# A change to a kernel

A Trainium2 kernel in Tile for eight cores. Each change is traced through the code before it is run; then its result is given, and at the end why.

## The inputs

From the reference program:

~~~python
kernel_name = 'mk_vit_tower_d1_tok_img768_r4_924ded'
~~~

The reference program's inputs, by name, type and shape, before any split over the cores:

~~~text
x: bfloat16 [8, 3, 128, 128]
L0_tok_gamma: bfloat16 [3840]
L0_tok_beta: bfloat16 [3840]
L0_tok_W: bfloat16 [3840, 192]
L0_tok_b: bfloat16 [192]
L0_attn_W_in: bfloat16 [902, 192]
L0_attn_conv_w: bfloat16 [512, 1, 4]
L0_attn_conv_b: bfloat16 [512]
L0_attn_dt_bias: bfloat16 [6]
L0_attn_A_log: bfloat16 [6]
L0_attn_D_param: bfloat16 [6]
L0_attn_norm_w: bfloat16 [384]
L0_attn_W_out: bfloat16 [192, 384]
L0_ffn_Ws: bfloat16 [192, 9]
L0_ffn_bs: bfloat16 [9]
L0_ffn_W1: bfloat16 [9, 192, 768]
L0_ffn_b1: bfloat16 [9, 768]
L0_ffn_W2: bfloat16 [9, 768, 192]
L0_ffn_b2: bfloat16 [9, 192]
~~~

## The kernel

This version passes the check below.

~~~python
from concourse import mybir, bass
import contextlib
F32 = mybir.dt.float32
BF = mybir.dt.bfloat16
U32 = mybir.dt.uint32
AF = mybir.ActivationFunctionType
OP = mybir.AluOpType
AX = mybir.AxisListType
ET = mybir.EngineType
def input_shard_spec():
    return {"x": (("core_a", "core_b", "hbm"), None, None, None)}
def bc(ap, axis, n):
    a = ap.unsqueeze(axis)
    shape = list(a.shape)
    shape[axis] = n
    return a.broadcast_to(shape)
def kernel(tc, ins, outs):
    nc = tc.nc
    ins = {k: v[tuple([slice(None)] * len(v.shape))] for k, v in ins.items()}
    x = ins["x"]
    out = outs[0][:, :, :]
    EPS = 1e-5
    es = contextlib.ExitStack()
    with es:
        cp = es.enter_context(tc.sbuf_pool(name="const", bufs=1))
        wk = es.enter_context(tc.sbuf_pool(name="work", bufs=1))
        ps = es.enter_context(tc.psum_pool(name="ps", bufs=1))
        es.enter_context(tc.manual_schedule(engines={ET.PE, ET.Activation, ET.SP, ET.DVE, ET.Pool}))
        def sb(shape, dt, name, pool=wk):
            return pool.tile(shape, dt, name=name)
        pa = ps.tile([128, 512], F32, name="pa")
        pb = ps.tile([128, 512], F32, name="pb")
        pc = ps.tile([128, 512], F32, name="pc")
        pd = ps.tile([128, 512], F32, name="pd")
        px_pool = contextlib.ExitStack()
        pxp = px_pool.enter_context(tc.psum_pool(name="pxp", bufs=1))
        pX = pxp.tile([128, 4, 2, 256], F32, name="pX")
        Xa = sb([128, 5, 3, 128], BF, "Xa")
        nc.vector.memset(Xa[0:1, 3].rearrange("p c w -> p (c w)").bitcast(U32), 0)
        nc.vector.memset(Xa[96:128, 4].rearrange("p c w -> p (c w)").bitcast(U32), 0)
        nc.vector.memset(Xa[:, 1, :, 0:1], 0.0)
        nc.vector.memset(Xa[:, 2, :, 127:128], 0.0)
        xh = x[0].rearrange("c h w -> h c w")
        nc.sync.dma_start(out=Xa[:, 0], in_=xh)
        nc.scalar.dma_start(out=Xa[1:128, 3], in_=xh[0:127])
        nc.sync.dma_start(out=Xa[0:127, 4], in_=xh[1:128])
        Wz = sb([128, 3, 192], BF, "Wz", cp)
        Wx = sb([128, 4, 192], BF, "Wx", cp)
        Win = ins["L0_attn_W_in"]
        cw = sb([128, 4, 4], BF, "cw", cp)
        nc.scalar.dma_start(out=cw[:], in_=ins["L0_attn_conv_w"].rearrange("(p j) o k -> p j (o k)", j=4))
        nc.scalar.dma_start(out=Wx[:], in_=Win[384:896, :].rearrange("(p j) m -> p j m", j=4))
        nc.sync.dma_start(out=Wz[:], in_=Win[0:384, :].rearrange("(p j) m -> p j m", j=3))
        Wt = sb([128, 30, 192], BF, "Wt", cp)
        tokW = ins["L0_tok_W"]
        def tokrows(t, width, c0, cn):
            return bass.AP(t.tensor, t.offset + c0, [[30 * width, 8], [240 * width, 16], [1, cn]])
        gb = sb([128, 2, 30], BF, "gb", cp)
        nc.scalar.dma_start(out=gb[:, 0], in_=tokrows(ins["L0_tok_gamma"], 1, 0, 30))
        nc.scalar.dma_start(out=gb[:, 1], in_=tokrows(ins["L0_tok_beta"], 1, 0, 30))
        for g in range(6):
            nc.sync.dma_start(out=Wt[:, g * 5:(g + 1) * 5, :], in_=tokrows(tokW, 192, g * 960, 960))
        Wo = sb([128, 384], BF, "Wo", cp)
        Wo2 = sb([64, 384], BF, "Wo2", cp)
        nc.sync.dma_start(out=Wo[:], in_=ins["L0_attn_W_out"][0:128, :])
        nc.sync.dma_start(out=Wo2[:], in_=ins["L0_attn_W_out"][128:192, :])
        w1a = sb([128, 9, 768], BF, "w1a", cp)
        w1b = sb([65, 9, 768], BF, "w1b", cp)
        w2 = sb([128, 9, 6, 192], BF, "w2", cp)
        W1, W2 = ins["L0_ffn_W1"], ins["L0_ffn_W2"]
        for e0 in range(0, 9, 3):
            nc.sync.dma_start(out=w1a[:, e0:e0 + 3, :], in_=W1[e0:e0 + 3, 0:128, :].rearrange("e d f -> d e f"))
            nc.sync.dma_start(out=w1b[0:64, e0:e0 + 3, :], in_=W1[e0:e0 + 3, 128:192, :].rearrange("e d f -> d e f"))
        for e0, e1 in [(0, 2), (2, 4), (4, 6), (6, 7), (7, 8), (8, 9)]:
            nc.sync.dma_start(out=w2[:, e0:e1], in_=W2[e0:e1].rearrange("e (p j) d -> p e (j d)", j=6))
        zz = sb([128, 512], BF, "zz", cp)
        nc.vector.memset(zz[:].bitcast(U32), 0)
        ident = sb([128, 128], BF, "ident", cp)
        ones = sb([128, 128], BF, "ones", cp)
        nc.vector.memset(ones[:], 1.0)
        def asel(o, i, pattern, base, cm, cmp, fill=0.0):
            nc.gpsimd.affine_select(out=o, in_=i, pattern=pattern, base=base, channel_multiplier=cm, compare_op=cmp, fill=fill)
        def warm(n, N=512, o=None):
            for _ in range(n):
                nc.tensor.matmul((pc if o is None else o)[:, 0:N], lhsT=zz[:, 0:128], rhs=zz[:, 0:N], start=True, stop=True)
        warm(9)
        asel(ident[:], ones[:], [[-1, 128]], 0, 1, OP.is_equal)
        J = sb([128, 32], BF, "J", cp)
        nc.vector.tensor_tensor(J[:], ident[:, 0:32], ident[:, 32:64], OP.add)
        nc.vector.tensor_tensor(J[:], J[:], ident[:, 64:96], OP.add)
        T = sb([128, 2, 240], BF, "T", cp)
        nc.vector.memset(T[:].rearrange("p a m -> p (a m)").bitcast(U32), 0)
        nc.vector.tensor_tensor(T[:, :, 112:128], J[:].rearrange("p (a h) -> p a h", a=2), ident[:, 96:128].rearrange("p (a h) -> p a h", a=2), OP.add)
        mk = sb([128, 2, 8], F32, "mk", cp)
        onef = sb([128, 8], F32, "onef", cp)
        nc.vector.memset(onef[:], 1.0)
        own = mk[:, 1]
        asel(own, onef[:], [[-16, 8]], 0, 1, OP.is_ge)
        asel(own, own, [[16, 8]], 15, -1, OP.is_ge)
        mt = sb([128, 2, 8], F32, "mt", cp)
        asel(mt[:, 0], onef[:], [[-16, 8]], 1, 1, OP.is_ge)
        asel(mt[:, 0], mt[:, 0], [[16, 8]], 14, -1, OP.is_ge)
        asel(mt[:, 1], onef[:], [[-16, 8]], -1, 1, OP.is_ge)
        asel(mt[:, 1], mt[:, 1], [[16, 8]], 16, -1, OP.is_ge)
        dg = sb([128, 16, 128], BF, "dg")
        for hf in range(2):
            asel(dg[:, hf * 8:hf * 8 + 8], bc(cw[:].rearrange("p j k -> p (j k)")[:, hf * 8:hf * 8 + 8], 2, 128), [[0, 8], [-1, 128]], 0, 1, OP.is_equal)
        Wdt = sb([6, 192], BF, "Wdt", cp)
        nc.gpsimd.dma_start(out=Wdt[:], in_=Win[896:902, :])
        WcT0 = sb([128, 4, 512], BF, "WcT0", cp)
        WcT1 = sb([65, 4, 512], BF, "WcT1", cp)
        WzT0 = sb([128, 384], BF, "WzT0", cp)
        WzT1 = sb([65, 384], BF, "WzT1", cp)
        WdtT0 = sb([128, 6], BF, "WdtT0", cp)
        WdtT1 = sb([65, 6], BF, "WdtT1", cp)
        trow = sb([66, 192], BF, "trow", cp)
        nc.vector.memset(trow[64:66, :], 0.0)
        nc.gpsimd.dma_start(out=trow[65:66, :], in_=ins["L0_tok_b"].unsqueeze(0))
        nc.gpsimd.dma_start(out=WcT1[64:65, 3, :], in_=ins["L0_attn_conv_b"].unsqueeze(0))
        nc.gpsimd.dma_start(out=WdtT1[64:65, :], in_=ins["L0_attn_dt_bias"].unsqueeze(0))
        Alog = sb([64, 6], BF, "Alog", cp)
        nc.gpsimd.dma_start(out=Alog[:], in_=ins["L0_attn_A_log"].partition_broadcast(64))
        Dp = sb([64, 6], BF, "Dp", cp)
        nc.gpsimd.dma_start(out=Dp[:], in_=ins["L0_attn_D_param"].partition_broadcast(64))
        nw = sb([128, 3], BF, "nw", cp)
        nc.gpsimd.dma_start(out=nw[:], in_=ins["L0_attn_norm_w"].rearrange("(j p) -> p j", p=128))
        U = sb([64, 64], BF, "U", cp)
        asel(U[:], ones[0:64, 0:64], [[1, 64]], 0, -1, OP.is_ge)
        Ls = sb([64, 64], BF, "Ls", cp)
        asel(Ls[:], ones[0:64, 0:64], [[-1, 64]], 0, 1, OP.is_gt)
        Ws0 = sb([128, 9], BF, "Ws0", cp)
        Ws1 = sb([65, 9], BF, "Ws1", cp)
        nc.gpsimd.dma_start(out=Ws0[:], in_=ins["L0_ffn_Ws"][0:128, :])
        nc.gpsimd.dma_start(out=Ws1[0:64, :], in_=ins["L0_ffn_Ws"][128:192, :])
        nc.gpsimd.dma_start(out=Ws1[64:65, :], in_=ins["L0_ffn_bs"].unsqueeze(0))
        b2 = sb([9, 192], BF, "b2", cp)
        nc.gpsimd.dma_start(out=b2[:], in_=ins["L0_ffn_b2"])
        nc.gpsimd.dma_start(out=w1b[64:65, :, :], in_=ins["L0_ffn_b1"].unsqueeze(0))
        iota9 = sb([64, 9], F32, "iota9", cp)
        nc.gpsimd.iota(iota9[:], [[1, 9]], base=0, channel_multiplier=0, allow_small_or_imprecise_dtypes=True)
        onec = sb([128, 1], F32, "onec", cp)
        nc.vector.memset(onec[:], 1.0)
        mhalf = sb([64, 1], F32, "mhalf", cp)
        nc.vector.memset(mhalf[:], -0.5)
        st = sb([64, 66], BF, "st")
        nc.vector.memset(st[:], 0.0)
        nc.scalar.preload_act_table_set("natural_log_exp_and_others")
        Xq = sb([128, 3, 128], F32, "Xq")
        nc.vector.tensor_copy(Xa[:, 1, :, 1:128], Xa[:, 0, :, 0:127])
        nc.vector.tensor_copy(Xa[:, 2, :, 0:127], Xa[:, 0, :, 1:128])
        nc.scalar.activation(Xq[:], Xa[:, 0], AF.Square)
        base = Xa[0:32, 0, 0, 0:1]
        ps0 = base.ap[0][0]
        for a in range(2):
            for q in range(8):
                for g in range(4):
                    bb = Xa[32 * g:32 * g + 32, 0, 0, 0:1]
                    mov = bass.AP(bb.tensor, bb.offset + 2 * q, [[ps0, 32], [128, 15], [1, 2], [16, 8]])
                    nc.tensor.matmul(pX[:, g, a, 0:240], lhsT=T[32 * g:32 * g + 32, a, 112 - 16 * q:240 - 16 * q], rhs=mov, start=(q == 0), stop=(q == 7), tile_position=(32 * g, 0))
        nc.vector.tensor_tensor(mt[:, 0], mt[:, 0], mt[:, 1], OP.add)
        nc.vector.scalar_tensor_tensor(mk[:, 0], own, 3.0, mt[:, 0], OP.mult, OP.add)
        AFt = sb([128, 2, 2, 8], F32, "AFt")
        bs = sb([128, 2, 9, 2], F32, "bs")
        bd = sb([128, 2, 9], F32, "bd")
        Lk = sb([128, 2, 2, 8, 8], F32, "Lk")
        nc.vector.memset(bs[:], 0.0)
        for d, src in enumerate([Xa[:, 0], Xq[:]]):
            nc.vector.tensor_reduce(AFt[:, d, 0], src.rearrange("p c (w k) -> p w c k", k=16), axis=AX.XY, op=OP.add)
            nc.vector.tensor_reduce(bs[:, d, 1:9, 0], src[:, :, 15:128:16].rearrange("p c j -> p j c"), axis=AX.X, op=OP.add)
            nc.vector.tensor_reduce(bs[:, d, 0:8, 1], src[:, :, 0:128:16].rearrange("p c j -> p j c"), axis=AX.X, op=OP.add)
            nc.vector.tensor_tensor(bd[:, d], bs[:, d, :, 0], bs[:, d, :, 1], OP.subtract)
            nc.vector.tensor_tensor(AFt[:, d, 1], bd[:, d, 0:8], bd[:, d, 1:9], OP.subtract)
            nc.vector.tensor_tensor(Lk[:, d], bc(AFt[:, d], 2, 8), bc(mk[:], 3, 8), OP.mult)
        xT = sb([128, 30, 66], BF, "xT")
        nc.gpsimd.tensor_copy(xT[:, :, 64:66], gb[:].rearrange("p t k -> p k t"))
        pXv = pX[:].rearrange("p g a c -> p (g a) c")[:, :, 0:240].rearrange("p r (k b w) -> p b k r w", b=2, w=8)
        def evac_v(b, k0, k1):
            o = xT[:, b * 15 + k0:b * 15 + k1, 0:64].rearrange("p k (r w) -> p k r w", w=8)
            nc.vector.tensor_tensor(o, pXv[:, b, k0:k1], bc(bc(gb[:, 0, b * 15 + k0:b * 15 + k1], 2, 8), 3, 8), OP.mult)
        P66 = pb[0:66, 0:192]
        P = pb[0:64, 0:192]
        def pmm(c):
            for k in range(c * 5, c * 5 + 5):
                nc.tensor.matmul(P66, lhsT=xT[:, k, :], rhs=Wt[:, k, :], start=(k == 0), stop=(k == 29))
        def wprep(j):
            for k in range(4):
                nc.tensor.matmul(pc[:, k * 128:(k + 1) * 128], lhsT=Wx[:, j, 0:128], rhs=dg[:, j * 4 + k, :], start=True, stop=True)
            for k in range(4):
                nc.tensor.matmul(pd[0:64, k * 128:(k + 1) * 128], lhsT=Wx[:, j, 128:192], rhs=dg[:, j * 4 + k, :], start=True, stop=True)
        def wevac(j, e0, e1):
            e0(WcT0[:, :, j:512:4], pc[:].rearrange("p (k c) -> p k c", k=4))
            e1(WcT1[0:64, :, j:512:4], pd[0:64, :].rearrange("p (k c) -> p k c", k=4))
        pS = pa[0:64, 0:2]
        for d in range(2):
            for f in range(2):
                nc.tensor.matmul(pa[0:64, d:d + 1], lhsT=Lk[:, d, f].rearrange("p a b -> p (a b)"), rhs=onec[:], start=(f == 0), stop=(f == 1))
        ms = sb([64, 2], F32, "ms")
        nmu = sb([64, 1], F32, "nmu")
        var0 = sb([64, 1], F32, "var0")
        lnv = sb([64, 1], F32, "lnv")
        rstd0 = sb([64, 1], F32, "rstd0")
        ev0 = sb([64, 1], F32, "ev0")
        for c in range(6):
            evac_v(c // 3, (c % 3) * 5, (c % 3) * 5 + 5)
        wprep(0)
        pmm(0)
        wevac(0, nc.scalar.copy, nc.scalar.copy)
        wprep(1)
        pmm(1)
        wevac(1, nc.scalar.copy, nc.scalar.copy)
        nc.vector.tensor_scalar(ms[:], pS, 1.0 / 3840, None, OP.mult)
        nc.vector.tensor_scalar(nmu[:], ms[:, 0:1], -1.0, None, OP.mult)
        nc.vector.scalar_tensor_tensor(var0[:], ms[:, 0:1], nmu[:], ms[:, 1:2], OP.mult, OP.add)
        nc.vector.tensor_scalar(var0[:], var0[:], EPS, None, OP.add)
        wprep(2)
        pmm(2)
        pmm(3)
        nc.scalar.activation(lnv[:], var0[:], AF.Ln)
        nc.scalar.activation(st[:, 65:66], lnv[:], AF.Exp, scale=0.5)
        nc.scalar.activation(rstd0[:], lnv[:], AF.Exp, scale=-0.5)
        nc.vector.tensor_copy(st[:, 64:65], nmu[:])
        nc.vector.tensor_scalar(ev0[:], var0[:], EPS, None, OP.mult)
        wevac(2, nc.scalar.copy, nc.vector.tensor_copy)
        pst = pa[0:66, 16:48].bitcast(BF)
        nc.tensor.transpose(pst, st[:], ident[0:64, 0:64])
        stT = sb([66, 64], BF, "stT")
        nc.vector.tensor_copy(stT[64:66, :], pst[64:66, :])
        wprep(3)
        wevac(3, nc.scalar.copy, nc.vector.tensor_copy)
        pmm(4)
        pmm(5)
        gbw = sb([66, 192], BF, "gbw")
        hP = sb([64, 192], F32, "hP")
        nc.vector.tensor_tensor(gbw[64:66, :], pb[64:66, 0:192], trow[64:66, :], OP.add)
        nc.scalar.copy(hP[:], P)
        pC = pa[0:64, 256:448]
        nc.tensor.matmul(pC, lhsT=stT[64:66, :], rhs=gbw[64:66, :], start=True, stop=True)
        nc.vector.tensor_tensor(hP[:], hP[:], pC, OP.add)
        pzt = pc[:].bitcast(BF)
        for j in range(3):
            nc.tensor.transpose(pzt[:, j * 128:(j + 1) * 128], Wz[:, j, 0:128], ident[:])
            nc.tensor.transpose(pzt[0:64, 384 + j * 128:384 + (j + 1) * 128], Wz[:, j, 128:192], ident[:])
        nc.tensor.transpose(pzt[:, 768:774], Wdt[:, 0:128], ident[0:6, 0:6])
        nc.tensor.transpose(pzt[0:64, 776:782], Wdt[:, 128:192], ident[0:6, 0:6])
        px_pool.close()
        ps2 = es.enter_context(tc.psum_pool(name="ps2", bufs=1))
        put = ps2.tile([128, 2, 64], BF, name="put")
        junk = ps2.tile([128, 512], F32, name="junk")
        pe_ = ps2.tile([128, 512], F32, name="pe_")
        pf_ = ps2.tile([128, 512], F32, name="pf_")
        bn = sb([64, 6], F32, "bn")
        mv = sb([64, 2], F32, "mv")
        nc.vector.bn_stats(bn[:], hP[:])
        nc.vector.bn_aggr(mv[:], bn[:])
        l1 = sb([64, 1], F32, "l1")
        r1 = sb([64, 1], F32, "r1")
        nc.scalar.activation(l1[:], mv[:, 1:2], AF.Ln, bias=ev0[:])
        nc.scalar.activation(r1[:], l1[:], AF.Exp, scale=-0.5)
        pot = pd[:].bitcast(BF)
        for j in range(3):
            nc.tensor.transpose(pot[:, j * 192:j * 192 + 128], Wo[:, j * 128:(j + 1) * 128], ident[:])
            nc.tensor.transpose(pot[:, j * 192 + 128:j * 192 + 192], Wo2[:, j * 128:(j + 1) * 128], ident[0:64, 0:64])
        warm(4, 256, junk)
        u = sb([64, 192], BF, "u")
        nc.vector.tensor_copy(WdtT0[:], pzt[:, 768:774])
        nc.vector.tensor_copy(WdtT1[0:64, :], pzt[0:64, 776:782])
        nc.vector.tensor_scalar(u[:], hP[:], mv[:, 0:1], r1[:], OP.subtract, OP.mult)
        expA = sb([64, 6], F32, "expA")
        nc.scalar.activation(expA[:], Alog[:], AF.Exp)
        nc.scalar.copy(WzT0[:].rearrange("m (p j) -> m j p", j=3), pzt[:, 0:384].rearrange("m (j p) -> m j p", j=3))
        nc.vector.tensor_copy(WzT1[0:64, :].rearrange("m (p j) -> m j p", j=3), pzt[0:64, 384:768].rearrange("m (j p) -> m j p", j=3))
        nwf = sb([128, 3], F32, "nwf", cp)
        nc.gpsimd.tensor_scalar(nwf[:], nw[:], 0.5, None, OP.mult)
        WoT = sb([128, 3, 192], BF, "WoT", cp)
        uT0 = sb([128, 67], BF, "uT0")
        uT1 = sb([65, 67], BF, "uT1")
        nc.gpsimd.memset(uT0[:, 0:3], 0.0)
        nc.gpsimd.memset(uT1[0:64, 0:3], 0.0)
        nc.gpsimd.memset(uT1[64:65, :], 1.0)
        nc.gpsimd.memset(WcT1[64:65, 0:3, :], 0.0)
        nc.gpsimd.memset(WzT1[64:65, :], 0.0)
        vT0 = sb([128, 64], BF, "vT0")
        vT1 = sb([65, 64], BF, "vT1")
        nc.gpsimd.memset(vT1[64:65, :], 1.0)
        Uq = sb([64, 64], F32, "Uq", cp)
        nc.gpsimd.tensor_scalar(Uq[:], U[:], 0.25, None, OP.mult)
        Dh = sb([64, 6], BF, "Dh", cp)
        nc.gpsimd.tensor_scalar(Dh[:], Dp[:], 0.5, None, OP.mult)
        DI = sb([64, 6, 64], BF, "DI", cp)
        asel(DI[:], bc(Dh[:], 2, 64), [[0, 6], [-1, 64]], 0, 1, OP.is_equal)
        nc.tensor.transpose(put[:, 0, :], u[:, 0:128], ident[0:64, 0:64])
        nc.tensor.transpose(put[0:64, 1, :], u[:, 128:192], ident[0:64, 0:64])
        nc.vector.tensor_copy(uT0[:, 3:67], put[:, 0, :])
        nc.scalar.copy(uT1[0:64, 3:67], put[0:64, 1, :])
        h0 = sb([64, 192], F32, "h0")
        nc.gpsimd.tensor_scalar(h0[:], hP[:], rstd0[:], None, OP.mult)
        U0 = uT0[:, 3:67]
        U1 = uT1[:, 3:67]
        pdt = pa[0:64, 0:6]
        nc.tensor.matmul(pdt, lhsT=U0, rhs=WdtT0[:], start=True, stop=False)
        nc.tensor.matmul(pdt, lhsT=U1, rhs=WdtT1[:], start=False, stop=True)
        pBC = pc[0:64, 0:128].rearrange("p (a t) -> p a t", a=2)
        for a in range(2):
            for k in range(4):
                nc.tensor.matmul(pBC[:, a], lhsT=WcT0[:, k, 384 + a * 64:448 + a * 64], rhs=uT0[:, k:k + 64], start=(k == 0), stop=False)
                nc.tensor.matmul(pBC[:, a], lhsT=WcT1[:, k, 384 + a * 64:448 + a * 64], rhs=uT1[:, k:k + 64], start=False, stop=(k == 3))
        px = pe_[0:64, 0:384]
        for k in range(4):
            nc.tensor.matmul(px, lhsT=uT0[:, k:k + 64], rhs=WcT0[:, k, 0:384], start=(k == 0), stop=False)
            nc.tensor.matmul(px, lhsT=uT1[:, k:k + 64], rhs=WcT1[:, k, 0:384], start=False, stop=(k == 3))
        pz = pb[:, 256:448]
        for j in range(3):
            nc.tensor.matmul(pb[:, 256 + j * 64:320 + j * 64], lhsT=WzT0[:, j * 128:(j + 1) * 128], rhs=U0, start=True, stop=False)
            nc.tensor.matmul(pb[:, 256 + j * 64:320 + j * 64], lhsT=WzT1[:, j * 128:(j + 1) * 128], rhs=U1, start=False, stop=True)
        sp = sb([64, 6], F32, "sp")
        nc.vector.tensor_scalar(sp[:], pdt, 40.0, None, OP.min)
        spe = sb([64, 6], F32, "spe")
        nc.scalar.activation(spe[:], sp[:], AF.Exp)
        spl = sb([64, 6], F32, "spl")
        nc.scalar.activation(spl[:], spe[:], AF.Ln, bias=1.0)
        nc.scalar.preload_act_table_set("exp_and_others")
        dt = sb([64, 6], F32, "dt")
        nc.vector.tensor_tensor(dt[:], pdt, spl[:], OP.max)
        dA = sb([64, 6], F32, "dA")
        nc.vector.scalar_tensor_tensor(dA[:], dt[:], -1.0, expA[:], OP.mult, OP.mult)
        rA = sb([64, 6, 64], BF, "rA")
        nc.vector.tensor_tensor(rA[:], bc(dA[:], 2, 64), bc(U[:], 1, 6), OP.mult)
        dth = sb([64, 6], F32, "dth")
        nc.vector.tensor_scalar(dth[:], dt[:], 0.5, None, OP.mult)
        pseg = pa[0:64, 128:512]
        nc.tensor.matmul(pseg, lhsT=Ls[:], rhs=rA[:].rearrange("p h l -> p (h l)"), start=True, stop=True)
        nc.vector.tensor_tensor(WoT[:], pot[:, 0:576].rearrange("p (j d) -> p j d", j=3), bc(nwf[:], 2, 192), OP.mult)
        tBC = sb([64, 2, 64], F32, "tBC")
        nc.scalar.activation(tBC[:], pBC, AF.Tanh, scale=0.5)
        BC = sb([64, 2, 64], BF, "BC")
        nc.vector.scalar_tensor_tensor(BC[:], tBC[:], 1.0, pBC, OP.add, OP.mult)
        tx = sb([64, 384], F32, "tx")
        nc.scalar.activation(tx[:], px, AF.Tanh, scale=0.5)
        E = sb([64, 6, 64], BF, "E")
        nc.scalar.activation(E[:].rearrange("p h l -> p (h l)"), pseg, AF.Exp)
        tz = sb([128, 192], F32, "tz")
        nc.scalar.activation(tz[:], pz, AF.Tanh, scale=0.5)
        nc.scalar.preload_act_table_set("gelu_and_others")
        pG = pc[0:64, 128:192]
        nc.tensor.matmul(pG, lhsT=BC[:, 0, :], rhs=BC[:, 1, :], start=True, stop=True)
        xs = sb([64, 6, 64], BF, "xs")
        nc.vector.scalar_tensor_tensor(xs[:].rearrange("p h c -> p (h c)"), tx[:], 1.0, px, OP.add, OP.mult)
        Gm = sb([64, 64], BF, "Gm")
        nc.vector.tensor_tensor(Gm[:], pG, Uq[:], OP.mult)
        xdt = sb([64, 6, 64], BF, "xdt")
        nc.gpsimd.tensor_tensor(xdt[:], xs[:], bc(dth[:], 2, 64), OP.mult)
        M = sb([64, 6, 64], BF, "M")
        nc.vector.tensor_tensor(M[:], E[:], bc(Gm[:], 1, 6), OP.mult)
        sz = sb([128, 192], BF, "sz")
        nc.vector.scalar_tensor_tensor(sz[:], tz[:], 1.0, pz, OP.add, OP.mult)
        py = pc[:, 256:448]
        for h in range(6):
            o = pc[(h % 2) * 64:(h % 2) * 64 + 64, 256 + (h // 2) * 64:320 + (h // 2) * 64]
            nc.tensor.matmul(o, lhsT=xs[:, h, :], rhs=DI[:, h, :], start=True, stop=False)
            nc.tensor.matmul(o, lhsT=xdt[:, h, :], rhs=M[:, h, :], start=False, stop=True)
        gT = sb([128, 3, 64], BF, "gT")
        nc.vector.tensor_tensor(gT[:].rearrange("p j t -> p (j t)"), py, sz[:], OP.mult)
        sq = sb([128, 3, 64], BF, "sq")
        nc.scalar.activation(sq[:], gT[:], AF.Square)
        pO = pe_[0:64, 0:192]
        for j in range(3):
            nc.tensor.matmul(pO, lhsT=gT[:, j, :], rhs=WoT[:, j, :], start=(j == 0), stop=(j == 2))
        pq = pa[0:64, 8:9]
        for j in range(3):
            nc.tensor.matmul(pq, lhsT=sq[:, j, :], rhs=ones[:, 0:1], start=(j == 0), stop=(j == 2))
        vq = sb([64, 1], F32, "vq")
        nc.vector.tensor_scalar(vq[:], pq, 0.25 / 384, EPS, OP.mult, OP.add)
        rq = sb([64, 1], F32, "rq")
        nc.gpsimd.tensor_tensor(rq[:], vq[:], mhalf[:], OP.pow)
        h1 = sb([64, 192], F32, "h1")
        nc.vector.scalar_tensor_tensor(h1[:], pO, rq[:], h0[:], OP.mult, OP.add)
        bn2 = sb([64, 6], F32, "bn2")
        mv2 = sb([64, 2], F32, "mv2")
        nc.vector.bn_stats(bn2[:], h1[:])
        nc.vector.bn_aggr(mv2[:], bn2[:])
        ve2 = sb([64, 1], F32, "ve2")
        nc.vector.tensor_scalar(ve2[:], mv2[:, 1:2], EPS, None, OP.add)
        r2 = sb([64, 1], F32, "r2")
        nc.gpsimd.tensor_tensor(r2[:], ve2[:], mhalf[:], OP.pow)
        v = sb([64, 192], BF, "v")
        nc.vector.tensor_scalar(v[:], h1[:], mv2[:, 0:1], r2[:], OP.subtract, OP.mult)
        warm(14, 256, junk)
        nc.tensor.transpose(put[:, 0, :], v[:, 0:128], ident[0:64, 0:64])
        nc.tensor.transpose(put[0:64, 1, :], v[:, 128:192], ident[0:64, 0:64])
        nc.vector.tensor_copy(vT0[:], put[:, 0, :])
        nc.scalar.copy(vT1[0:64, :], put[0:64, 1, :])
        phs = [pc, pd, pe_, pf_]
        hTs = [sb([128, 448], BF, f"hT{i}") for i in range(4)]
        for t in hTs:
            nc.gpsimd.memset(t[:, 384:448], 0.0)
        def w1mm(e):
            ph = phs[e % 4]
            for j in range(6):
                nc.tensor.matmul(ph[:, j * 64:(j + 1) * 64], lhsT=w1a[:, e, j:768:6], rhs=vT0[:], start=True, stop=False)
                nc.tensor.matmul(ph[:, j * 64:(j + 1) * 64], lhsT=w1b[:, e, j:768:6], rhs=vT1[:], start=False, stop=True)
        def gelu(e):
            nc.scalar.activation(hTs[e % 4][:, 0:384], phs[e % 4][:, 0:384], AF.Gelu)
        pl = pa[0:64, 0:9]
        nc.tensor.matmul(pl, lhsT=vT0[:], rhs=Ws0[:], start=True, stop=False)
        nc.tensor.matmul(pl, lhsT=vT1[:], rhs=Ws1[:], start=False, stop=True)
        w1mm(0)
        w1mm(1)
        lg = sb([64, 9], F32, "lg")
        nc.vector.tensor_copy(lg[:], pl)
        m8 = sb([64, 8], F32, "m8")
        nc.vector.max(m8[:], lg[:])
        hm = sb([64, 1], F32, "hm")
        nc.vector.tensor_scalar(hm[:], m8[:, 0:1], -0.5, None, OP.mult)
        ix = sb([64, 8], U32, "ix")
        nc.vector.max_index(ix[:], m8[:], lg[:])
        gelu(0)
        th = sb([64, 9], F32, "th")
        nc.scalar.activation(th[:], lg[:], AF.Tanh, scale=0.5, bias=hm[:])
        gelu(1)
        w1mm(2)
        w1mm(3)
        gelu(2)
        gelu(3)
        ixf = sb([64, 1], F32, "ixf")
        nc.vector.tensor_copy(ixf[:], ix[:, 0:1])
        den = sb([64, 9], F32, "den")
        nc.vector.tensor_scalar(den[:], th[:], -1.0, 1.0, OP.mult, OP.add)
        rden = sb([64, 9], F32, "rden")
        nc.vector.reciprocal(rden[:], den[:])
        ex = sb([64, 9], F32, "ex")
        sm = sb([64, 1], F32, "sm")
        nc.vector.scalar_tensor_tensor(ex[:], th[:], 1.0, rden[:], OP.add, OP.mult, accum_out=sm[:])
        pe = sb([64, 1], F32, "pe")
        nc.vector.reciprocal(pe[:], sm[:])
        we = sb([64, 9], F32, "we")
        nc.vector.tensor_scalar(we[:], iota9[:], ixf[:], pe[:], OP.is_equal, OP.mult)
        ope = sb([64, 1], F32, "ope")
        nc.vector.tensor_scalar(ope[:], pe[:], -1.0, 1.0, OP.mult, OP.add)
        nc.vector.tensor_tensor(we[:, 0:1], we[:, 0:1], ope[:], OP.add)
        web = sb([64, 9], BF, "web")
        nc.vector.tensor_copy(web[:], we[:])
        pwT = put[0:9, 0, :]
        nc.tensor.transpose(pwT, web[:], ident[0:64, 0:64])
        wT = sb([9, 64], BF, "wT")
        nc.vector.tensor_copy(wT[:], pwT)
        pb2 = junk[0:64, 0:192]
        nc.tensor.matmul(pb2, lhsT=wT[:], rhs=b2[:], start=True, stop=True)
        acc = sb([64, 192], F32, "acc")
        nc.vector.tensor_tensor(acc[:], pb2, h1[:], OP.add)
        osb = sb([64, 192], BF, "osb")
        def w2mm(e):
            po = [pa, pb][e % 2][:, 256:448]
            for j in range(6):
                nc.tensor.matmul(po, lhsT=hTs[e % 4][:, j * 64:j * 64 + 128], rhs=w2[:, e, j, :], start=(j == 0), stop=(j == 5))
            nc.vector.scalar_tensor_tensor((osb if e == 8 else acc)[:], po[0:64], we[:, e:e + 1], acc[:], OP.mult, OP.add)
        for e in range(9):
            if e + 4 < 9:
                w1mm(e + 4)
            w2mm(e)
            if e + 4 < 9:
                gelu(e + 4)
        every = sb([64, 8, 192], BF, "every")
        with tc.collective(replica_groups=[list(range(8))], shared_outs=[every[:]], sems=1) as cc:
            (recv,) = cc.sems
            cc.remote_dma_broadcast_einops(every[:], osb[:], remote_sem=recv, repeat="R p f -> S p R f")
            cc.wait_inc(recv, 16, acquire=[every[:]])
        nc.sync.dma_start(out=out.rearrange("b n d -> n b d"), in_=every[:])
~~~

## The check

Each version is built for the chip and then run in the instruction-level simulator with its race detector on. The run must end, and the outputs must be finite and agree with the reference within bounds. A version can fail by a data race, a semaphore race, a deadlock, NaN or inf, wrong values, a read of memory that it has not written, or a refusal by the build. The simulator fills memory that was never written with NaN and refuses most reads of bytes that still belong to an earlier tile. Tile gives a tile its slot at its first write; tiles of one tag take their slots in the order in which the code first writes them, while other ready work may be reordered; a deadlock over slots is found when the kernel is built.

## Change 1, to the kernel above

~~~diff
--- before.py
+++ after.py
@@ -43,12 +43,12 @@
         xh = x[0].rearrange("c h w -> h c w")
         nc.sync.dma_start(out=Xa[:, 0], in_=xh)
         nc.scalar.dma_start(out=Xa[1:128, 3], in_=xh[0:127])
+        nc.scalar.preload_act_table_set("natural_log_exp_and_others")
         nc.sync.dma_start(out=Xa[0:127, 4], in_=xh[1:128])
         Wz = sb([128, 3, 192], BF, "Wz", cp)
         Wx = sb([128, 4, 192], BF, "Wx", cp)
         Win = ins["L0_attn_W_in"]
         cw = sb([128, 4, 4], BF, "cw", cp)
-        nc.scalar.dma_start(out=cw[:], in_=ins["L0_attn_conv_w"].rearrange("(p j) o k -> p j (o k)", j=4))
         nc.scalar.dma_start(out=Wx[:], in_=Win[384:896, :].rearrange("(p j) m -> p j m", j=4))
         nc.sync.dma_start(out=Wz[:], in_=Win[0:384, :].rearrange("(p j) m -> p j m", j=3))
         Wt = sb([128, 30, 192], BF, "Wt", cp)
@@ -84,6 +84,7 @@
             for _ in range(n):
                 nc.tensor.matmul((pc if o is None else o)[:, 0:N], lhsT=zz[:, 0:128], rhs=zz[:, 0:N], start=True, stop=True)
         warm(9)
+        nc.gpsimd.dma_start(out=cw[:], in_=ins["L0_attn_conv_w"].rearrange("(p j) o k -> p j (o k)", j=4))
         asel(ident[:], ones[:], [[-1, 128]], 0, 1, OP.is_equal)
         J = sb([128, 32], BF, "J", cp)
         nc.vector.tensor_tensor(J[:], ident[:, 0:32], ident[:, 32:64], OP.add)
@@ -122,8 +123,8 @@
         nc.gpsimd.dma_start(out=Alog[:], in_=ins["L0_attn_A_log"].partition_broadcast(64))
         Dp = sb([64, 6], BF, "Dp", cp)
         nc.gpsimd.dma_start(out=Dp[:], in_=ins["L0_attn_D_param"].partition_broadcast(64))
-        nw = sb([128, 3], BF, "nw", cp)
-        nc.gpsimd.dma_start(out=nw[:], in_=ins["L0_attn_norm_w"].rearrange("(j p) -> p j", p=128))
+        nw = sb([128, 384], BF, "nw", cp)
+        nc.gpsimd.dma_start(out=nw[:], in_=ins["L0_attn_norm_w"].partition_broadcast(128))
         U = sb([64, 64], BF, "U", cp)
         asel(U[:], ones[0:64, 0:64], [[1, 64]], 0, -1, OP.is_ge)
         Ls = sb([64, 64], BF, "Ls", cp)
@@ -136,15 +137,15 @@
         b2 = sb([9, 192], BF, "b2", cp)
         nc.gpsimd.dma_start(out=b2[:], in_=ins["L0_ffn_b2"])
         nc.gpsimd.dma_start(out=w1b[64:65, :, :], in_=ins["L0_ffn_b1"].unsqueeze(0))
+        nc.gpsimd.tensor_tensor(Wo[:], Wo[:], nw[:], OP.mult)
+        nc.gpsimd.tensor_tensor(Wo2[:], Wo2[:], nw[0:64, :], OP.mult)
         iota9 = sb([64, 9], F32, "iota9", cp)
         nc.gpsimd.iota(iota9[:], [[1, 9]], base=0, channel_multiplier=0, allow_small_or_imprecise_dtypes=True)
         onec = sb([128, 1], F32, "onec", cp)
         nc.vector.memset(onec[:], 1.0)
         mhalf = sb([64, 1], F32, "mhalf", cp)
         nc.vector.memset(mhalf[:], -0.5)
-        st = sb([64, 66], BF, "st")
-        nc.vector.memset(st[:], 0.0)
-        nc.scalar.preload_act_table_set("natural_log_exp_and_others")
+        st = sb([64, 2], BF, "st")
         Xq = sb([128, 3, 128], F32, "Xq")
         nc.vector.tensor_copy(Xa[:, 1, :, 1:128], Xa[:, 0, :, 0:127])
         nc.vector.tensor_copy(Xa[:, 2, :, 0:127], Xa[:, 0, :, 1:128])
@@ -171,17 +172,20 @@
             nc.vector.tensor_tensor(bd[:, d], bs[:, d, :, 0], bs[:, d, :, 1], OP.subtract)
             nc.vector.tensor_tensor(AFt[:, d, 1], bd[:, d, 0:8], bd[:, d, 1:9], OP.subtract)
             nc.vector.tensor_tensor(Lk[:, d], bc(AFt[:, d], 2, 8), bc(mk[:], 3, 8), OP.mult)
-        xT = sb([128, 30, 66], BF, "xT")
-        nc.gpsimd.tensor_copy(xT[:, :, 64:66], gb[:].rearrange("p t k -> p k t"))
+        xT = sb([128, 30, 128], BF, "xT")
+        nc.gpsimd.memset(xT[:, 0:25, 66:128], 0.0)
+        nc.scalar.copy(xT[:, 0:25, 64:66], gb[:, :, 0:25].rearrange("p t k -> p k t"))
         pXv = pX[:].rearrange("p g a c -> p (g a) c")[:, :, 0:240].rearrange("p r (k b w) -> p b k r w", b=2, w=8)
         def evac_v(b, k0, k1):
             o = xT[:, b * 15 + k0:b * 15 + k1, 0:64].rearrange("p k (r w) -> p k r w", w=8)
             nc.vector.tensor_tensor(o, pXv[:, b, k0:k1], bc(bc(gb[:, 0, b * 15 + k0:b * 15 + k1], 2, 8), 3, 8), OP.mult)
-        P66 = pb[0:66, 0:192]
         P = pb[0:64, 0:192]
+        pgb = pb[64:128, 0:192]
         def pmm(c):
             for k in range(c * 5, c * 5 + 5):
-                nc.tensor.matmul(P66, lhsT=xT[:, k, :], rhs=Wt[:, k, :], start=(k == 0), stop=(k == 29))
+                if c < 5:
+                    nc.tensor.matmul(pgb, lhsT=xT[:, k, 64:128], rhs=Wt[:, k, :], start=(k == 0), stop=(k == 24))
+                nc.tensor.matmul(P, lhsT=xT[:, k, 0:64], rhs=Wt[:, k, :], start=(k == 0), stop=(k == 29))
         def wprep(j):
             for k in range(4):
                 nc.tensor.matmul(pc[:, k * 128:(k + 1) * 128], lhsT=Wx[:, j, 0:128], rhs=dg[:, j * 4 + k, :], start=True, stop=True)
@@ -200,106 +204,115 @@
         lnv = sb([64, 1], F32, "lnv")
         rstd0 = sb([64, 1], F32, "rstd0")
         ev0 = sb([64, 1], F32, "ev0")
-        for c in range(6):
+        wprep(0)
+        for c in range(5):
             evac_v(c // 3, (c % 3) * 5, (c % 3) * 5 + 5)
-        wprep(0)
+            if c == 0:
+                nc.vector.tensor_scalar(ms[:], pS, 1.0 / 3840, None, OP.mult)
+                nc.vector.tensor_scalar(nmu[:], ms[:, 0:1], -1.0, None, OP.mult)
+                nc.vector.tensor_scalar(st[:, 0:1], ms[:, 0:1], -1.0, None, OP.mult)
+                nc.vector.scalar_tensor_tensor(var0[:], ms[:, 0:1], nmu[:], ms[:, 1:2], OP.mult, OP.add)
+                nc.vector.tensor_scalar(var0[:], var0[:], EPS, None, OP.add)
+        nc.vector.tensor_scalar(ev0[:], var0[:], EPS, None, OP.mult)
         pmm(0)
         wevac(0, nc.scalar.copy, nc.scalar.copy)
+        nc.scalar.activation(lnv[:], var0[:], AF.Ln)
+        nc.scalar.activation(st[:, 1:2], lnv[:], AF.Exp, scale=0.5)
+        nc.scalar.activation(rstd0[:], lnv[:], AF.Exp, scale=-0.5)
         wprep(1)
         pmm(1)
+        pmm(2)
         wevac(1, nc.scalar.copy, nc.scalar.copy)
-        nc.vector.tensor_scalar(ms[:], pS, 1.0 / 3840, None, OP.mult)
-        nc.vector.tensor_scalar(nmu[:], ms[:, 0:1], -1.0, None, OP.mult)
-        nc.vector.scalar_tensor_tensor(var0[:], ms[:, 0:1], nmu[:], ms[:, 1:2], OP.mult, OP.add)
-        nc.vector.tensor_scalar(var0[:], var0[:], EPS, None, OP.add)
-        wprep(2)
-        pmm(2)
-        pmm(3)
-        nc.scalar.activation(lnv[:], var0[:], AF.Ln)
-        nc.scalar.activation(st[:, 65:66], lnv[:], AF.Exp, scale=0.5)
-        nc.scalar.activation(rstd0[:], lnv[:], AF.Exp, scale=-0.5)
-        nc.vector.tensor_copy(st[:, 64:65], nmu[:])
-        nc.vector.tensor_scalar(ev0[:], var0[:], EPS, None, OP.mult)
-        wevac(2, nc.scalar.copy, nc.vector.tensor_copy)
         pst = pa[0:66, 16:48].bitcast(BF)
-        nc.tensor.transpose(pst, st[:], ident[0:64, 0:64])
+        nc.tensor.transpose(pst[64:66, :], st[:], ident[0:64, 0:64], tile_position=(0, 64))
         stT = sb([66, 64], BF, "stT")
         nc.vector.tensor_copy(stT[64:66, :], pst[64:66, :])
+        pms = pa[:, 64:192].rearrange("p (s t) -> p s t", s=2)
+        for t in range(2):
+            nc.tensor.matmul(pms[:, t], lhsT=st[:, t:t + 1].broadcast_to([64, 128]), rhs=ident[0:64, 0:64], start=True, stop=True)
+        wprep(2)
+        t1 = sb([128, 5, 64], BF, "t1")
+        t3 = sb([128, 5, 64], BF, "t3")
+        gl = gb[:, 0, 25:30]
+        bl = gb[:, 1, 25:30]
+        mst = sb([128, 2, 64], F32, "mst")
+        nc.vector.tensor_copy(mst[:], pms)
+        nc.vector.tensor_tensor(t1[:].rearrange("p k (r w) -> p k r w", w=8), pXv[:, 1, 10:15], bc(mst[:, 0].rearrange("p (r w) -> p r w", w=8), 1, 5), OP.add)
+        nc.gpsimd.tensor_tensor(t3[:], bc(mst[:, 1], 1, 5), bc(bl, 2, 64), OP.mult)
+        nc.vector.tensor_tensor(t1[:], t1[:], bc(gl, 2, 64), OP.mult)
+        nc.vector.tensor_tensor(xT[:, 25:30, 0:64], t1[:], t3[:], OP.add)
+        pmm(3)
+        wevac(2, nc.scalar.copy, nc.vector.tensor_copy)
+        gbw = sb([66, 192], BF, "gbw")
+        nc.vector.tensor_tensor(gbw[64:66, :], pb[64:66, 0:192], trow[64:66, :], OP.add)
         wprep(3)
+        pmm(4)
         wevac(3, nc.scalar.copy, nc.vector.tensor_copy)
-        pmm(4)
+        nc.tensor.matmul(P, lhsT=stT[64:66, :], rhs=gbw[64:66, :], start=False, stop=False)
         pmm(5)
-        gbw = sb([66, 192], BF, "gbw")
-        hP = sb([64, 192], F32, "hP")
-        nc.vector.tensor_tensor(gbw[64:66, :], pb[64:66, 0:192], trow[64:66, :], OP.add)
-        nc.scalar.copy(hP[:], P)
-        pC = pa[0:64, 256:448]
-        nc.tensor.matmul(pC, lhsT=stT[64:66, :], rhs=gbw[64:66, :], start=True, stop=True)
-        nc.vector.tensor_tensor(hP[:], hP[:], pC, OP.add)
+        px_pool.close()
+        ps2 = es.enter_context(tc.psum_pool(name="ps2", bufs=1))
+        put = ps2.tile([128, 2, 64], F32, name="put")
+        junk = ps2.tile([128, 512], F32, name="junk")
+        pe_ = ps2.tile([128, 512], F32, name="pe_")
+        pf_ = ps2.tile([128, 512], F32, name="pf_")
+        bn = sb([64, 6], F32, "bn")
+        mv = sb([64, 2], F32, "mv")
+        nc.vector.bn_stats(bn[:], P)
+        nc.vector.bn_aggr(mv[:], bn[:])
+        l1 = sb([64, 1], F32, "l1")
+        r1 = sb([64, 1], F32, "r1")
+        nc.scalar.activation(l1[:], mv[:, 1:2], AF.Ln, bias=ev0[:])
+        nc.scalar.activation(r1[:], l1[:], AF.Exp, scale=-0.5)
         pzt = pc[:].bitcast(BF)
         for j in range(3):
             nc.tensor.transpose(pzt[:, j * 128:(j + 1) * 128], Wz[:, j, 0:128], ident[:])
             nc.tensor.transpose(pzt[0:64, 384 + j * 128:384 + (j + 1) * 128], Wz[:, j, 128:192], ident[:])
         nc.tensor.transpose(pzt[:, 768:774], Wdt[:, 0:128], ident[0:6, 0:6])
         nc.tensor.transpose(pzt[0:64, 776:782], Wdt[:, 128:192], ident[0:6, 0:6])
-        px_pool.close()
-        ps2 = es.enter_context(tc.psum_pool(name="ps2", bufs=1))
-        put = ps2.tile([128, 2, 64], BF, name="put")
-        junk = ps2.tile([128, 512], F32, name="junk")
-        pe_ = ps2.tile([128, 512], F32, name="pe_")
-        pf_ = ps2.tile([128, 512], F32, name="pf_")
-        bn = sb([64, 6], F32, "bn")
-        mv = sb([64, 2], F32, "mv")
-        nc.vector.bn_stats(bn[:], hP[:])
-        nc.vector.bn_aggr(mv[:], bn[:])
-        l1 = sb([64, 1], F32, "l1")
-        r1 = sb([64, 1], F32, "r1")
-        nc.scalar.activation(l1[:], mv[:, 1:2], AF.Ln, bias=ev0[:])
-        nc.scalar.activation(r1[:], l1[:], AF.Exp, scale=-0.5)
         pot = pd[:].bitcast(BF)
         for j in range(3):
             nc.tensor.transpose(pot[:, j * 192:j * 192 + 128], Wo[:, j * 128:(j + 1) * 128], ident[:])
             nc.tensor.transpose(pot[:, j * 192 + 128:j * 192 + 192], Wo2[:, j * 128:(j + 1) * 128], ident[0:64, 0:64])
-        warm(4, 256, junk)
+        warm(2, 512, junk)
         u = sb([64, 192], BF, "u")
+        nc.vector.tensor_scalar(u[:], P, mv[:, 0:1], None, OP.subtract)
+        dr1 = sb([64, 64], BF, "dr1")
+        nc.vector.tensor_scalar(dr1[:], ident[0:64, 0:64], r1[:], None, OP.mult)
         nc.vector.tensor_copy(WdtT0[:], pzt[:, 768:774])
         nc.vector.tensor_copy(WdtT1[0:64, :], pzt[0:64, 776:782])
-        nc.vector.tensor_scalar(u[:], hP[:], mv[:, 0:1], r1[:], OP.subtract, OP.mult)
         expA = sb([64, 6], F32, "expA")
-        nc.scalar.activation(expA[:], Alog[:], AF.Exp)
-        nc.scalar.copy(WzT0[:].rearrange("m (p j) -> m j p", j=3), pzt[:, 0:384].rearrange("m (j p) -> m j p", j=3))
-        nc.vector.tensor_copy(WzT1[0:64, :].rearrange("m (p j) -> m j p", j=3), pzt[0:64, 384:768].rearrange("m (j p) -> m j p", j=3))
-        nwf = sb([128, 3], F32, "nwf", cp)
-        nc.gpsimd.tensor_scalar(nwf[:], nw[:], 0.5, None, OP.mult)
+        h0 = sb([64, 192], F32, "h0")
         WoT = sb([128, 3, 192], BF, "WoT", cp)
         uT0 = sb([128, 67], BF, "uT0")
         uT1 = sb([65, 67], BF, "uT1")
         nc.gpsimd.memset(uT0[:, 0:3], 0.0)
         nc.gpsimd.memset(uT1[0:64, 0:3], 0.0)
         nc.gpsimd.memset(uT1[64:65, :], 1.0)
-        nc.gpsimd.memset(WcT1[64:65, 0:3, :], 0.0)
         nc.gpsimd.memset(WzT1[64:65, :], 0.0)
         vT0 = sb([128, 64], BF, "vT0")
         vT1 = sb([65, 64], BF, "vT1")
         nc.gpsimd.memset(vT1[64:65, :], 1.0)
+        nc.gpsimd.memset(WcT1[64:65, 0:3, :], 0.0)
         Uq = sb([64, 64], F32, "Uq", cp)
         nc.gpsimd.tensor_scalar(Uq[:], U[:], 0.25, None, OP.mult)
         Dh = sb([64, 6], BF, "Dh", cp)
         nc.gpsimd.tensor_scalar(Dh[:], Dp[:], 0.5, None, OP.mult)
         DI = sb([64, 6, 64], BF, "DI", cp)
         asel(DI[:], bc(Dh[:], 2, 64), [[0, 6], [-1, 64]], 0, 1, OP.is_equal)
-        nc.tensor.transpose(put[:, 0, :], u[:, 0:128], ident[0:64, 0:64])
-        nc.tensor.transpose(put[0:64, 1, :], u[:, 128:192], ident[0:64, 0:64])
+        nc.tensor.matmul(put[:, 0, :], lhsT=u[:, 0:128], rhs=dr1[:], start=True, stop=True)
+        nc.tensor.matmul(put[0:64, 1, :], lhsT=u[:, 128:192], rhs=dr1[:], start=True, stop=True)
         nc.vector.tensor_copy(uT0[:, 3:67], put[:, 0, :])
         nc.scalar.copy(uT1[0:64, 3:67], put[0:64, 1, :])
-        h0 = sb([64, 192], F32, "h0")
-        nc.gpsimd.tensor_scalar(h0[:], hP[:], rstd0[:], None, OP.mult)
+        nc.scalar.activation(expA[:], Alog[:], AF.Exp)
+        nc.scalar.copy(WzT0[:].rearrange("m (p j) -> m j p", j=3), pzt[:, 0:384].rearrange("m (j p) -> m j p", j=3))
+        nc.vector.tensor_copy(WzT1[0:64, :].rearrange("m (p j) -> m j p", j=3), pzt[0:64, 384:768].rearrange("m (j p) -> m j p", j=3))
         U0 = uT0[:, 3:67]
         U1 = uT1[:, 3:67]
         pdt = pa[0:64, 0:6]
         nc.tensor.matmul(pdt, lhsT=U0, rhs=WdtT0[:], start=True, stop=False)
         nc.tensor.matmul(pdt, lhsT=U1, rhs=WdtT1[:], start=False, stop=True)
-        pBC = pc[0:64, 0:128].rearrange("p (a t) -> p a t", a=2)
+        pBC = pf_[0:64, 0:128].rearrange("p (a t) -> p a t", a=2)
         for a in range(2):
             for k in range(4):
                 nc.tensor.matmul(pBC[:, a], lhsT=WcT0[:, k, 384 + a * 64:448 + a * 64], rhs=uT0[:, k:k + 64], start=(k == 0), stop=False)
@@ -308,10 +321,6 @@
         for k in range(4):
             nc.tensor.matmul(px, lhsT=uT0[:, k:k + 64], rhs=WcT0[:, k, 0:384], start=(k == 0), stop=False)
             nc.tensor.matmul(px, lhsT=uT1[:, k:k + 64], rhs=WcT1[:, k, 0:384], start=False, stop=(k == 3))
-        pz = pb[:, 256:448]
-        for j in range(3):
-            nc.tensor.matmul(pb[:, 256 + j * 64:320 + j * 64], lhsT=WzT0[:, j * 128:(j + 1) * 128], rhs=U0, start=True, stop=False)
-            nc.tensor.matmul(pb[:, 256 + j * 64:320 + j * 64], lhsT=WzT1[:, j * 128:(j + 1) * 128], rhs=U1, start=False, stop=True)
         sp = sb([64, 6], F32, "sp")
         nc.vector.tensor_scalar(sp[:], pdt, 40.0, None, OP.min)
         spe = sb([64, 6], F32, "spe")
@@ -329,7 +338,11 @@
         nc.vector.tensor_scalar(dth[:], dt[:], 0.5, None, OP.mult)
         pseg = pa[0:64, 128:512]
         nc.tensor.matmul(pseg, lhsT=Ls[:], rhs=rA[:].rearrange("p h l -> p (h l)"), start=True, stop=True)
-        nc.vector.tensor_tensor(WoT[:], pot[:, 0:576].rearrange("p (j d) -> p j d", j=3), bc(nwf[:], 2, 192), OP.mult)
+        nc.scalar.activation(h0[:], P, AF.Copy, scale=rstd0[:])
+        pz = pb[:, 256:448]
+        for j in range(3):
+            nc.tensor.matmul(pb[:, 256 + j * 64:320 + j * 64], lhsT=WzT0[:, j * 128:(j + 1) * 128], rhs=U0, start=True, stop=False)
+            nc.tensor.matmul(pb[:, 256 + j * 64:320 + j * 64], lhsT=WzT1[:, j * 128:(j + 1) * 128], rhs=U1, start=False, stop=True)
         tBC = sb([64, 2, 64], F32, "tBC")
         nc.scalar.activation(tBC[:], pBC, AF.Tanh, scale=0.5)
         BC = sb([64, 2, 64], BF, "BC")
@@ -340,8 +353,8 @@
         nc.scalar.activation(E[:].rearrange("p h l -> p (h l)"), pseg, AF.Exp)
         tz = sb([128, 192], F32, "tz")
         nc.scalar.activation(tz[:], pz, AF.Tanh, scale=0.5)
-        nc.scalar.preload_act_table_set("gelu_and_others")
-        pG = pc[0:64, 128:192]
+        nc.scalar.activation(WoT[:], pot[:, 0:576].rearrange("p (j d) -> p j d", j=3), AF.Copy, scale=0.5)
+        pG = pf_[0:64, 128:192]
         nc.tensor.matmul(pG, lhsT=BC[:, 0, :], rhs=BC[:, 1, :], start=True, stop=True)
         xs = sb([64, 6, 64], BF, "xs")
         nc.vector.scalar_tensor_tensor(xs[:].rearrange("p h c -> p (h c)"), tx[:], 1.0, px, OP.add, OP.mult)
@@ -353,15 +366,16 @@
         nc.vector.tensor_tensor(M[:], E[:], bc(Gm[:], 1, 6), OP.mult)
         sz = sb([128, 192], BF, "sz")
         nc.vector.scalar_tensor_tensor(sz[:], tz[:], 1.0, pz, OP.add, OP.mult)
-        py = pc[:, 256:448]
+        py = pf_[:, 256:448]
         for h in range(6):
-            o = pc[(h % 2) * 64:(h % 2) * 64 + 64, 256 + (h // 2) * 64:320 + (h // 2) * 64]
+            o = pf_[(h % 2) * 64:(h % 2) * 64 + 64, 256 + (h // 2) * 64:320 + (h // 2) * 64]
             nc.tensor.matmul(o, lhsT=xs[:, h, :], rhs=DI[:, h, :], start=True, stop=False)
             nc.tensor.matmul(o, lhsT=xdt[:, h, :], rhs=M[:, h, :], start=False, stop=True)
         gT = sb([128, 3, 64], BF, "gT")
         nc.vector.tensor_tensor(gT[:].rearrange("p j t -> p (j t)"), py, sz[:], OP.mult)
         sq = sb([128, 3, 64], BF, "sq")
         nc.scalar.activation(sq[:], gT[:], AF.Square)
+        nc.scalar.preload_act_table_set("gelu_and_others")
         pO = pe_[0:64, 0:192]
         for j in range(3):
             nc.tensor.matmul(pO, lhsT=gT[:, j, :], rhs=WoT[:, j, :], start=(j == 0), stop=(j == 2))
@@ -378,15 +392,15 @@
         mv2 = sb([64, 2], F32, "mv2")
         nc.vector.bn_stats(bn2[:], h1[:])
         nc.vector.bn_aggr(mv2[:], bn2[:])
-        ve2 = sb([64, 1], F32, "ve2")
-        nc.vector.tensor_scalar(ve2[:], mv2[:, 1:2], EPS, None, OP.add)
         r2 = sb([64, 1], F32, "r2")
-        nc.gpsimd.tensor_tensor(r2[:], ve2[:], mhalf[:], OP.pow)
+        nc.gpsimd.tensor_scalar(r2[:], mv2[:, 1:2], EPS, -0.5, OP.add, OP.pow)
         v = sb([64, 192], BF, "v")
-        nc.vector.tensor_scalar(v[:], h1[:], mv2[:, 0:1], r2[:], OP.subtract, OP.mult)
-        warm(14, 256, junk)
-        nc.tensor.transpose(put[:, 0, :], v[:, 0:128], ident[0:64, 0:64])
-        nc.tensor.transpose(put[0:64, 1, :], v[:, 128:192], ident[0:64, 0:64])
+        nc.vector.tensor_scalar(v[:], h1[:], mv2[:, 0:1], None, OP.subtract)
+        dr2 = sb([64, 64], BF, "dr2")
+        nc.vector.tensor_scalar(dr2[:], ident[0:64, 0:64], r2[:], None, OP.mult)
+        warm(7, 512, junk)
+        nc.tensor.matmul(put[:, 0, :], lhsT=v[:, 0:128], rhs=dr2[:], start=True, stop=True)
+        nc.tensor.matmul(put[0:64, 1, :], lhsT=v[:, 128:192], rhs=dr2[:], start=True, stop=True)
         nc.vector.tensor_copy(vT0[:], put[:, 0, :])
         nc.scalar.copy(vT1[0:64, :], put[0:64, 1, :])
         phs = [pc, pd, pe_, pf_]
@@ -437,26 +451,28 @@
         ope = sb([64, 1], F32, "ope")
         nc.vector.tensor_scalar(ope[:], pe[:], -1.0, 1.0, OP.mult, OP.add)
         nc.vector.tensor_tensor(we[:, 0:1], we[:, 0:1], ope[:], OP.add)
+        osb = sb([64, 192], BF, "osb")
+        acc = sb([64, 192], F32, "acc")
         web = sb([64, 9], BF, "web")
         nc.vector.tensor_copy(web[:], we[:])
-        pwT = put[0:9, 0, :]
-        nc.tensor.transpose(pwT, web[:], ident[0:64, 0:64])
         wT = sb([9, 64], BF, "wT")
-        nc.vector.tensor_copy(wT[:], pwT)
+        pwT = put[0:9, 1, 0:32].bitcast(BF)
         pb2 = junk[0:64, 0:192]
-        nc.tensor.matmul(pb2, lhsT=wT[:], rhs=b2[:], start=True, stop=True)
-        acc = sb([64, 192], F32, "acc")
-        nc.vector.tensor_tensor(acc[:], pb2, h1[:], OP.add)
-        osb = sb([64, 192], BF, "osb")
         def w2mm(e):
             po = [pa, pb][e % 2][:, 256:448]
             for j in range(6):
                 nc.tensor.matmul(po, lhsT=hTs[e % 4][:, j * 64:j * 64 + 128], rhs=w2[:, e, j, :], start=(j == 0), stop=(j == 5))
-            nc.vector.scalar_tensor_tensor((osb if e == 8 else acc)[:], po[0:64], we[:, e:e + 1], acc[:], OP.mult, OP.add)
+            nc.vector.scalar_tensor_tensor((osb if e == 8 else acc)[:], po[0:64], we[:, e:e + 1], (h1 if e == 0 else acc)[:], OP.mult, OP.add)
         for e in range(9):
             if e + 4 < 9:
                 w1mm(e + 4)
             w2mm(e)
+            if e == 2:
+                nc.tensor.transpose(pwT, web[:], ident[0:64, 0:64])
+                nc.vector.tensor_copy(wT[:], pwT)
+            if e == 4:
+                nc.tensor.matmul(pb2, lhsT=wT[:], rhs=b2[:], start=True, stop=True)
+                nc.vector.tensor_tensor(acc[:], pb2, acc[:], OP.add)
             if e + 4 < 9:
                 gelu(e + 4)
         every = sb([64, 8, 192], BF, "every")
~~~

### Trace

1. Hunks, in order.
 - The table preload moves up on ACT. The `cw` load moves to the Pool queue.
 - `nw` becomes [128, 384]. Pool multiplies `Wo` and `Wo2` by it in place.
 - `st` becomes [64, 2] and its memset goes.
 - `xT` becomes [128, 30, 128] with a zero fill for k 0..24. Bank pb now holds two groups, `P` on partitions 0..63 and `pgb` on 64..127.
 - The statistics move earlier, `pms` is added in pa, and chunks k 25..29 get their own mean and beta terms directly in `xT`.
 - The `gbw` read moves, and the correction matmul joins `P`.
 - `hP` is gone. `put` is F32. `dr1`/`dr2` carry the scales. `pBC`, `pG` and `py` move from pc to pf_.
 - `h0` and `WoT` go to ACT, `pz` is later, and `r2` is one Pool op.
 - The `pb2` bias joins `acc` at e == 4.

2. `cw` and the Pool queue. The load is issued on Pool before the `ident` select, and `dg` reads `cw` later under that name, so the data dependence is tracked. `Wo[:] * nw[:]` needs the sync load of `Wo` and the Pool load of `nw`; neither depends on a later Pool instruction, so no cycle forms. Rows of `Wo` are output dims and columns are the 384 channels; the old factor at [p, j] was channel j*128+p, which is column j*128+p here. The fold is right, and the 0.5 returns in `scale=0.5` on `WoT`.

3. Is every byte of `xT` written before it is read? Columns 0:64: `evac_v` for c=0 writes k 0..4, c=2 writes 10..14, and c=4 (b=1, k0=5) writes 20..24; `xT[:, 25:30, 0:64]` comes from `t1 + t3`. Columns 64:66 are copied for k 0..24, and 66:128 are zeroed for k 0..24. `pmm(5)` skips `pgb` through `if c < 5`, so columns 64:128 of k 25..29 are never read. Covered.

4. Two open groups in bank pb. `P` writes quadrants 0 and 1, `pgb` quadrants 2 and 3. The Trainium skill's PSUM page says `first_mm` clears bits over the bank times the quadrants written, and that groups in different quadrants are independent. At k=0 each `start` clears only its own half. The page also allows different column tiles in one bank on disjoint partitions.

5. `st`, `pst`, `pms`. `st[:, 0:1]` is written by DVE and `st[:, 1:2]` by ACT, so no unwritten column remains. The transpose of [64, 2] lands in `pst[64:66, :]`, with column position 64 matching the output start. `pms[:, t]` has lhsT [64, 128] holding st[k, t] in every column and rhs the identity, so out[m, n] = st[n, t]; columns 64..191 of pa fit the bank. `mst` therefore holds -mean and std per token in every partition.

6. Chunks k 25..29. `t1 = (x + nmu) * gl`, `t3 = std * bl`, and the sum goes to `xT`. Indices: `pXv[:, 1, 10:15]` is b=1, k 10..14, chunks 25..29, matching `gb[..., 25:30]`. These five chunks carry their own mean and beta terms, so the rank-2 correction must cover exactly k 0..24.

7. Does `gbw` cover k 0..24? The order in the code is:
 `pmm(3)`
 `wevac(2, nc.scalar.copy, nc.vector.tensor_copy)`
 `nc.vector.tensor_tensor(gbw[64:66, :], pb[64:66, 0:192], trow[64:66, :], OP.add)`
 `wprep(3)`
 `pmm(4)`
 By hand: `pmm(0)` adds k 0..4 into `pgb`, `pmm(2)` adds 10..14, `pmm(3)` adds 15..19. `gbw` is then read. `pmm(4)` runs k 20..24 with `c < 5` true and adds to `pgb`, closing it at `stop=(k == 24)`, after the read. Dependences follow code order: the DVE read comes after `pmm(3)`, and `pmm(4)`'s write of pb follows the read. No race arises, and the bytes are written, hence finite; the PSUM page says that hardware allows a synchronised read of a partial sum. What `gbw` holds is gamma@W and beta@W over k 0..19 only.

8. Could k 20..24 be corrected elsewhere? Those chunks come from `evac_v` for c=4, which multiplies by gamma alone, with no mean and no beta. The only later use is `nc.tensor.matmul(P, lhsT=stT[64:66, :], rhs=gbw[64:66, :], start=False, stop=False)`, which takes the old `gbw`. No later instruction reads `pb[64:66]` before pb is reused. So `P` lacks nmu*(gamma@W) + std*(beta@W) over five of thirty chunks, 640 of 3840 features.

9. How large is that? With gamma near one, beta zero and pixels of zero mean, the loss is below one percent. With a drawn beta or a pixel mean away from zero it shifts every token of `P`, hence `u`, `h0` and the top-1 choice from `max_index`. The input draw is not printed, so the size remains open.

10. The correction matmul otherwise. K=2 at partitions 64:66 accumulates into `P` where k=0 set the bits; `pmm(5)` continues with start False since k=25..29. Its rows lie inside the 128-row tile of its neighbours, so it is not a concurrent disjoint row tile.

11. pX release. The last reader of `pX` is the `t1` add, and the first writes of `put`, `junk`, `pe_`, `pf_` come after the close; four banks replace four. `put` at 512 bytes takes one bank.

12. LN1 and `P` lifetime. `bn_stats` and `u` read `P` directly on DVE. `put = u.T @ diag(r1)` equals the scaled transpose. `h0` reads `P` before the code issues `pz`, and `pz` uses columns 256..447, whose `start` clears bits and not data.

13. pc to pf_. `pzt` stays in pc until both `WzT` copies; nothing writes pc until `w1mm(0)`. In pf_, `pBC` is complete before `pG` starts, and `py` pairs close one by one. `w1mm(3)` follows the `gT` read.

14. Tail. `r2` applies add EPS, then pow -0.5, from SBUF on Pool. `pwT` is [9, 32] F32 viewed as [9, 64] BF, after the `vT1` copy. `acc` is first written at e=0 from `h1`; the bias is added at e=4; e=8 writes `osb`. All nine terms and the bias are present.

15. Weighing. Orders, space and written bytes hold. The one fault is certain on every schedule: `gbw` is taken before `pmm(4)` adds k 20..24. The forecast is wrong finite values; the doubt is whether the undisplayed inputs make the missing term small enough for the bounds.

Verdict before the run: it gives wrong values (chance of passing: 27 in 100).

### Result

The version was refused by the build.

~~~text
AssertionError: tensor_scalar on nc.gpsimd: op0=add and op1=pow must each be one of bypass, add, subtract, mult, max, min, is_equal, is_gt, is_ge, is_le, is_lt, the Pool engine's TENSOR_SCALAR op set (neuron-cc: NCC_IXCG966 "Instruction engine check failed (Pool)"; a bit-vector op pair is a Vector-engine-only form there, NCC_IBIR766). not_equal and the bit-vector ops run on nc.vector.tensor_scalar; divide, pow, mod and abs_max on neither engine's tensor_scalar
~~~

## Trying a fix

The assertion names `tensor_scalar` on nc.gpsimd with op0=add and op1=pow. The line is `nc.gpsimd.tensor_scalar(r2[:], mv2[:, 1:2], EPS, -0.5, OP.add, OP.pow)`, which the change put in place of a DVE add and a Pool `tensor_tensor` pow. The message's list holds add but not pow, and gives pow to neither engine's `tensor_scalar`. A repair has to supply the power in another form: `rq` already takes it through Pool `tensor_tensor` with `mhalf`, so `r2` returns to that pair. The other Pool `tensor_scalar` calls printed use mult only. Behind this refusal, step 7's fault remains: `gbw` reads `pb[64:66]` before `pmm(4)` adds k 20..24. That read must follow `pmm(4)`, whose k=24 also closes `pgb`; it still precedes the correction matmul.

~~~diff
--- before.py
+++ after.py
@@ -245,7 +245,7 @@
         wevac(2, nc.scalar.copy, nc.vector.tensor_copy)
         gbw = sb([66, 192], BF, "gbw")
-        nc.vector.tensor_tensor(gbw[64:66, :], pb[64:66, 0:192], trow[64:66, :], OP.add)
         wprep(3)
         pmm(4)
+        nc.vector.tensor_tensor(gbw[64:66, :], pb[64:66, 0:192], trow[64:66, :], OP.add)
         wevac(3, nc.scalar.copy, nc.vector.tensor_copy)
         nc.tensor.matmul(P, lhsT=stT[64:66, :], rhs=gbw[64:66, :], start=False, stop=False)
@@ -394,5 +394,7 @@
         nc.vector.bn_aggr(mv2[:], bn2[:])
         r2 = sb([64, 1], F32, "r2")
-        nc.gpsimd.tensor_scalar(r2[:], mv2[:, 1:2], EPS, -0.5, OP.add, OP.pow)
+        ve2 = sb([64, 1], F32, "ve2")
+        nc.vector.tensor_scalar(ve2[:], mv2[:, 1:2], EPS, None, OP.add)
+        nc.gpsimd.tensor_tensor(r2[:], ve2[:], mhalf[:], OP.pow)
         v = sb([64, 192], BF, "v")
         nc.vector.tensor_scalar(v[:], h1[:], mv2[:, 0:1], None, OP.subtract)
~~~

The pow returns to a form that the passing kernel used, so the refusal should go. With `gbw` read after `pmm(4)`, the rank-2 correction covers k 0..24, and `t1 + t3` covers k 25..29. The new tile `ve2` costs 32 bytes per partition. The remaining risks are a build rule in the lines after `r2`, not reached so far, and the bf16 scales `dr1` and `dr2` shifting a top-1 choice; both seem small beside the two faults closed. Chance of passing: 83 in 100.

The patched version passed the check.

The run confirms that the refusal is gone and that the patched version meets the check, which is not a run on a chip. The patch cures the refusal. It gives up the single Pool instruction for `r2`; the add alone could also sit on Pool, since add is on the list. Moving the `gbw` read puts it behind `wprep(3)` and `pmm(4)`. It had no overlap with `pmm(4)` to lose, since the writes of `pmm(4)` to pb waited for the early read. No run tested that hunk alone, so what the early read alone would have done is unproven.

## Why change 1 failed

The deciding rule comes from the message: what Pool accepts is set per instruction form, and both ops of a `tensor_scalar` are tested by the build, before any simulation. Before the change the power was a `tensor_tensor` with the exponent as a tensor, which the builder takes.

The second fault, which the refusal hid, follows from code order. On hardware, a synchronised read placed between two matmuls of one accumulation group gets the partial sum, because the later matmul waits for the read. The order is free of a race, but k 20..24 are missing.

On a chip. The build refuses this version, so no program exists and nothing reaches a chip.

The trace in hindsight. Step 14 went wrong. It says "`r2` applies add EPS, then pow -0.5, from SBUF on Pool", which checks the memory and the arithmetic but not whether Pool's `tensor_scalar` takes pow. The printed kernel gave a sign: each pow in it is a `tensor_tensor` with `mhalf`, and its Pool `tensor_scalar` calls use mult alone. That is a hint and not the rule.

Step 15 then forecast wrong values, though a refusal by the build comes before any run. Its "The one fault" is false as well, since the version held two.

On the order and the chunks covered, steps 7 and 8 hold: columns 64:66 of k 20..24 enter `pgb` after the read, and nothing later makes up for them. The patched version reads after `pmm(4)`. Whether the omission alone would exceed the bounds was not run, and step 9's "below one percent" was given without arithmetic.

To carry over. When a change moves an op into another instruction form or onto another engine, as here pow from a Pool `tensor_tensor` into a `tensor_scalar`, check each op against the set that this form allows on that engine. An op accepted in one instruction form need not be accepted in another.
